# A change to a kernel

A Trainium2 kernel in raw Bass. Each change is traced through the code before it is run; then its result is given, and at the end why.

## The inputs

From the reference program:

~~~python
kernel_name = 'mk_sandwich_d1_jaxref_r4_6e304d'
~~~

The reference program's inputs, by name, type and shape:

~~~text
L0_attn_x: float32 [8, 1024, 256]
L0_attn_norm_w: float32 [256]
L0_attn_in_proj_w: float32 [256, 1024]
L0_attn_conv_w: float32 [512, 1, 4]
L0_attn_conv_b: float32 [512]
L0_attn_A_log: float32 [512, 16]
L0_attn_D: float32 [512]
L0_attn_x_proj_w: float32 [512, 33]
L0_attn_dt_proj_w: float32 [1, 512]
L0_attn_dt_proj_b: float32 [512]
L0_attn_out_proj_w: float32 [512, 256]
L0_ffn_gate_weight: float32 [16, 256]
L0_ffn_e_bias: float32 [16]
L0_ffn_gate_proj: float32 [16, 128, 256]
L0_ffn_up_proj: float32 [16, 128, 256]
L0_ffn_down_proj: float32 [16, 256, 128]
~~~

## The kernel

This version passes the check below. Parts that the changes do not touch are left out, as marked.

~~~python
from contextlib import ExitStack
import numpy as np
import concourse.bass as bass
from concourse import mybir
F32 = mybir.dt.float32
I32 = mybir.dt.int32
ALU = mybir.AluOpType
ACT = mybir.ActivationFunctionType
AX = mybir.AxisListType
P = 128
BATCH, SEQ, DM = (8, 1024, 256)
DI, NS, TAPS = (512, 16, 4)
NE, NG, DE, TOPK, TOPG = (16, 4, 128, 4, 2)
CH = 512
TB = CH // P
KM = DM // P
MT = DI // P
HALVES = SEQ // CH
NC = BATCH * HALVES
SG = 4
CB = P // SG
NSIG = NS // SG
NBETA = P // CB
GPC = MT * NSIG
NGRP = NC * GPC
HIST = TAPS - 1
NH, NTH, NWD = (3, 3, 4)
DVE_CONV = (0, 1)
PE_CONV = (2, 3)
MOFF = 10
LN_EPS, RMS_EPS = (1e-05, 1e-06)
RSQRT_MAGIC = float(1597463007)
assert NSIG == 4 and NBETA == 4 and MT == 4 and NE == GPC and KM == 2 and TB == 4
FILLS = ['b2', 'k2', 'r0', 'r1', 'b3', 'k3', 'z0', 'xp', 'x0', 'x1', 'rt', 'db', 'z1', 'ct', 'z2', 'z3', 'xT0', 'xT1', 'b0', 'b1']
E_FILLS = ('xT0', 'xT1', 'b0', 'b1')
P_FILLS = ('r0', 'r1', 'x0', 'x1', 'rt', 'ct')
FREED_BY = dict(xT0='xT0', xT1='xT1', b0='tap0', b1='tap1', b2='raw2', b3='raw3', k2='tap2', k3='tap3', z0='z0', z1='z1', z2='z2', z3='z3', xp='xd', db='dt', r0='rev0', r1='rev1', x0='x2T0', x1='x2T1', rt='sig', ct='cmT')
def in_e(p):
    return 0 <= p + 2 < NC
def in_f(p):
    return 0 <= p + 1 < NC
def in_p(p):
    return 0 <= p - 1 < NC
def fills_of(p):
    return [f for f in FILLS if (in_e(p) if f in E_FILLS else in_p(p) if f in P_FILLS else in_f(p))]
FILL_NO = {pf: k for k, pf in enumerate([(p, f) for p in range(-2, NC + 1) for f in fills_of(p)])}
FILL_AT = {k: pf for pf, k in FILL_NO.items()}
def rsqrt_names(tag):
    return [f'{tag}_half', f'{tag}_guess'] + [f'{tag}_{s}{n}' for n in range(3) for s in ('a', 'b', 'y')]
class Steps:
    def __init__(self, sem, names):
        self.sem, self.names, self.per = (sem, names, len(names))
        assert len(set(names)) == len(names)
    def at(self, c, name):
        return c * self.per + self.names.index(name) + 1
def sandwich_kernel(nc, x, w_in, w_out, w_gu, w_dn, w_x, w_rt, cols, alog, ebias, consts, sel_dt, out):
    with ExitStack() as ctx:
        def sb(name, shape, dt=F32):
            return ctx.enter_context(nc.sbuf_tensor(name, shape, dt))
        def pb(name):
            return ctx.enter_context(nc.psum_tensor(name, [P, 512], F32))
        def sem(name):
            return ctx.enter_context(nc.semaphore(name))
        def scratch(name, shape):
            return nc.dram_tensor(name, shape, F32, kind='Internal').ap()
        dt_d = scratch('dt_d', (NC * DI, CH))
        dx_d = scratch('dx_d', (NC * DI, CH))
        bc_d = scratch('bc_d', (NC * 2 * NS, CH))
        cm_d = scratch('cm_d', (NC * NE, CH))
        def tokens(t, c):
            return t.rearrange('(c b p) h -> c p b h', b=TB, p=P)[c]
        def channels(t, c):
            return t.rearrange('(c m p) t -> c p m t', m=MT, p=P)[c]
        Win = sb('Win', [P, KM, 2 * DI])
        Wout = sb('Wout', [P, MT, DM])
        Wgu = sb('Wgu', [P, KM, NE, 2 * DE])
        Wdn = sb('Wdn', [P, NWD, DM])
        Wx = sb('Wx', [P, MT, 2 * NS + 1])
        Wrt = sb('Wrt', [P, KM, NE])
        Cols = sb('Cols', [P, MT * (TAPS + 4) + KM])
        A = sb('A', [P, GPC * NBETA])
        Ddiag = sb('Ddiag', [P, MT, P])
        Kdiag = sb('Kdiag', [P, len(PE_CONV) * TAPS, P])
        Ebias = sb('Ebias', [P, TB * NE])
        Cst = sb('Cst', [P, P + CB + NG * NG + TB * NE + P])
        SelDt = sb('SelDt', [2 * NS + 1, P])
        conv_w = Cols[:, 0:MT * TAPS].rearrange('p (m k) -> p m k', m=MT)
        conv_b, dt_w, dt_b, d_col = (Cols[:, MT * (TAPS + k):MT * (TAPS + k + 1)] for k in range(4))
        norm_w = Cols[:, MT * (TAPS + 4):MT * (TAPS + 4) + KM]
        ident = Cst[:, 0:P]
        sel_y = Cst[:, P:P + CB]
        before_g = Cst[:, P + CB:P + CB + NG * NG]
        not_first = Cst[:, P + CB + NG * NG:P + CB + NG * NG + TB * NE]
        to_y = Cst[:, P + CB + NG * NG + TB * NE:]
        xin = sb('xin', [P, TB, DM])
        DX = sb('DX', [P, MT, CH])
        flat = DX[:, :, :].rearrange('p m t -> p (m t)')
        rn = flat[:, 0:TB * DM].rearrange('p (b h) -> p b h', b=TB)
        xT = sb('xT', [P, KM, CH])
        R = flat[:, 0:8 * TB * NE].rearrange('p (k e) -> p k e', k=8)
        my = sb('my', [P, TB, DM])[:, :, :]
        xd = sb('xd', [2 * NS + 1, CH])
        cmT = sb('cmT', [NE, CH])
        XB = sb('XB', [P, MT, HIST + CH])
        dt = XB[:, :, HIST:HIST + CH]
        XC = sb('XC', [P, 2, MT, CH])
        SZ = sb('SZ', [P, 2, MT, CH])
        ln1 = sb('ln1', [P, NC, 2, TB])
        e_s = sb('e_s', [P, 3, TB])
        e_nb = sb('e_nb', [P, TB])
        dtr = sb('dtr', [P, 2, NBETA, CH])
        dxr = sb('dxr', [P, 2, NBETA, CH])
        Bb = sb('Bb', [P, NSIG, CH])
        Cb = sb('Cb', [P, NSIG, CH])
        hs = sb('hs', [P, NH, NBETA, CH])
        carry = sb('carry', [P, GPC * NBETA])
        x1 = sb('x1', [P, 2, TB, DM])
        x2T = sb('x2T', [P, 2, KM, CH])
        p_s = sb('p_s', [P, 3, TB])
        b_s = sb('b_s', [P, 3, TB])
        p_w = sb('p_w', [P, 3, TB])
# ... lines 122 to 124 left out
        comb = sb('comb', [P, TB * NE])
        th = sb('th', [P, NTH, CH])
        cmb = sb('cmb', [P, 2, CH])
        z_s = sb('z_s', [P, 3, TB])
# ... lines 129 to 132 left out
        MY = [pb('MY0'), pb('MY1')]
        e_dve = Steps(sem('e_dve'), ['w1', 'w2', 'rs', 'nbs', 'nbr'])
        n_dve = Steps(sem('n_dve'), rsqrt_names('r'))
        e_act = Steps(sem('e_act'), ['sum', 'nm', 'sq', 'xr'])
        f_act = Steps(sem('f_act'), ['xT0', 'xT1', 'raw0', 'tap0', 'raw1', 'tap1', 'raw2', 'tap2', 'raw3', 'tap3', 'z0', 'silu_x', 'xd', 'dt', 'z1', 'z2', 'z3', 'silu_z'])
        f_dve = Steps(sem('f_dve'), [f'c{k}{m}' for m in DVE_CONV for k in range(HIST)] + ['hist', 'dx'])
        fp_full = sem('fp_full')
        s_u, s_dA, s_h, s_keep, s_c, s_y, y_gate = (sem(k) for k in ('s_u', 's_dA', 's_h', 's_keep', 's_c', 's_y', 'y_gate'))
        route = ['den', 'score', 'sfc', 'ps', 't1', 't2', 'gs', 'ggt', 'geq', 'gq', 'ga', 'gr', 'gm', 'tmp', 'top', 'gt', 'eq', 'ng', 'cs', 'cn', 'ok', 'sel', 'w', 'ws', 'we', 'wr', 'comb']
        p_dve = Steps(sem('p_dve'), ['w1', 'nb', 'x1', 'Bw1'] + rsqrt_names('q') + ['Bnb'] + route)
        p_act = Steps(sem('p_act'), ['xn0', 'xn1', 'rev0', 'rev1', 'nm', 'sq', 'ro', 'sum2', 'nm2', 'sq2', 'x2', 'x2T0', 'x2T1', 'sig', 'cmT'])
        m_g, m_u, m_d, m_th, m_v, m_w, m_a = (sem(k) for k in ('m_g', 'm_u', 'm_d', 'm_th', 'm_v', 'm_w', 'm_a'))
        z_act = Steps(sem('z_act'), ['my', 'nm', 'sq', 'zn'])
        z_dve = Steps(sem('z_dve'), ['w1'] + rsqrt_names('r') + ['nb', 'out'])
        ld_w, ld_w2, w_act, w_dve = (sem(k) for k in ('ld_w', 'ld_w2', 'w_act', 'w_dve'))
        ld_xin = sem('ld_xin')
        ld_x = [sem(f'ld_x{k}') for k in range(2)]
        ld_dt = [sem(f'ld_dt{k}') for k in range(2)]
        ld_dx = [sem(f'ld_dx{k}') for k in range(4)]
        ld_B = [sem(f'ld_B{s}') for s in range(NSIG)]
        ld_C = [sem(f'ld_C{s}') for s in range(NSIG)]
        ld_cm = [sem(f'ld_cm{k}') for k in range(2)]
        ld_wd = [sem(f'ld_wd{k}') for k in range(NWD)]
        st_dt, st_dx, st_xd, st_cm = (sem(k) for k in ('st_dt', 'st_dx', 'st_xd', 'st_cm'))
        st_out = [sem(f'st_out{k}') for k in range(2)]
        block = ctx.enter_context(nc.Block())
        early = [(Cst, consts), (Cols, cols), (Win, w_in), (A, alog), (Wx, w_x), (SelDt, sel_dt)]
        late = [(Wout, w_out), (Wrt, w_rt), (Ebias, ebias), (Wgu, w_gu)]
        def filled(p, f):
            return FILL_NO[p, f] + 1
        def expert_at(G):
            q = G - GPC - MOFF
            return q if 0 <= q < NC * NE else None
        def groups():
            for p in range(-2, NC + 2):
                for g in range(GPC):
                    yield (p, g, p * GPC + g)
        @block.sync
        def _(sp):
            def load_weights(lot, done):
                for t, src in lot:
                    sp.dma_start(t[tuple((slice(None) for _ in src.shape))], src).then_inc(done, 16)
            def load_xin(c):
                if c > 0:
                    sp.wait_ge(fp_full, filled(c - 3, 'xT1'))
                sp.dma_start(xin[:, :, :], tokens(x, c)).then_inc(ld_xin, 16)
            def load_dt(M):
                if M % MT == 0:
                    sp.wait_ge(st_dt, 16 * (M // MT + 1))
                if M >= 2:
                    sp.wait_ge(s_dA, (M - 1) * NSIG * NBETA)
                src = dt_d.rearrange('(M c b) t -> M c (b t)', b=NBETA, c=CB)[M]
                sp.dma_start(dtr[:, M % 2, :, :].rearrange('p b t -> p (b t)'), src.unsqueeze(1).broadcast_to([CB, SG, NBETA * CH])).then_inc(ld_dt[M % 2], 16)
            def load_dx(M, k):
                if M % MT == 0:
                    sp.wait_ge(st_dx, 16 * (M // MT + 1))
                if M >= 2:
                    sp.wait_ge(s_u, (M - 1) * NSIG)
                src = dx_d.rearrange('(M c k b) t -> M k c (b t)', k=2, b=2, c=CB)[M, k]
                sp.dma_start(dxr[:, M % 2, 2 * k:2 * k + 2, :].rearrange('p b t -> p (b t)'), src.unsqueeze(1).broadcast_to([CB, SG, 2 * CH])).then_inc(ld_dx[2 * (M % 2) + k], 16)
            def load_B(c, s):
                if s == 0:
                    sp.wait_ge(st_xd, 16 * (c + 1))
                if c > 0:
                    sp.wait_ge(s_u, c * GPC - NSIG + s + 1)
                src = bc_d.rearrange('(c k s g) t -> c k s g t', c=NC, k=2, s=NSIG)[c, 0, s]
                sp.dma_start(Bb[:, s, :], src.unsqueeze(0).broadcast_to([CB, SG, CH])).then_inc(ld_B[s], 16)
            def load_C(c, s):
                if c > 0:
                    sp.wait_ge(s_c, c * GPC - NSIG + s + 1)
                src = bc_d.rearrange('(c k s g) t -> c k s g t', c=NC, k=2, s=NSIG)[c, 1, s]
                sp.dma_start(Cb[:, s, :], src.unsqueeze(0).broadcast_to([CB, SG, CH])).then_inc(ld_C[s], 16)
            def load_cm(q):
                if q % NE == 0:
                    sp.wait_ge(st_cm, 16 * (q // NE + 1))
                if q >= 2:
                    sp.wait_ge(m_a, q - 1)
                sp.dma_start(cmb[:, q % 2, :], cm_d[q].partition_broadcast(P)).then_inc(ld_cm[q % 2], 16)
            def load_wd(q):
                if q >= NWD:
                    sp.wait_ge(m_d, q - NWD + 1)
                sp.dma_start(Wdn[:, q % NWD, :], w_dn[:, q % NE, :]).then_inc(ld_wd[q % NWD], 16)
            load_xin(0)
            load_weights(early, ld_w)
            for p, g, G in groups():
                c = p + 1
                q = expert_at(G - 1)
                if q is not None:
                    load_cm(q)
                q = expert_at(G)
                if q is not None:
                    load_wd(q)
                if in_f(p):
                    if g == 8:
                        sp.wait_ge(f_act.sem, f_act.at(c, 'xd'))
                        sp.dma_start(bc_d.rearrange('(c r) t -> c r t', c=NC)[c], xd[0:2 * NS, :]).then_inc(st_xd, 16)
                    if g == 10:
                        sp.wait_ge(f_act.sem, f_act.at(c, 'dt'))
                        sp.dma_start(channels(dt_d, c), dt).then_inc(st_dt, 16)
                    if g == 11:
                        sp.wait_ge(f_dve.sem, f_dve.at(c, 'dx'))
                        sp.dma_start(channels(dx_d, c), DX[:, :, :]).then_inc(st_dx, 16)
                if in_p(p) and g == 10:
                    sp.wait_ge(p_act.sem, p_act.at(p - 1, 'cmT'))
                    sp.dma_start(cm_d.rearrange('(c e) t -> c e t', c=NC)[p - 1], cmT[:, :]).then_inc(st_cm, 16)
                if 0 <= p < NC:
                    M = p * MT
                    if g in (4, 8):
                        load_dt(M + g // NSIG + 1)
# ... lines 242 to 274 left out
        def _(pe):
            pe.wait_ge(ld_w, 16 * len(early))
            pe.wait_ge(w_dve, 2)
            def bank_free(p, f):
                k = FILL_NO[p, f]
                if k > 0:
                    p0, f0 = FILL_AT[k - 1]
                    if f0 in P_FILLS:
                        pe.wait_ge(p_act.sem, p_act.at(p0 - 1, FREED_BY[f0]))
                    else:
                        pe.wait_ge(f_act.sem, f_act.at(p0 + (2 if f0 in E_FILLS else 1), FREED_BY[f0]))
            def e_turn(p, q):
                c = p + 2
                bank_free(p, f'xT{q}')
                if q == 0:
                    pe.wait_ge(e_act.sem, e_act.at(c, 'xr'))
                for b in range(TB):
                    mm = pe.transpose(FP[:, b * P:(b + 1) * P], xin[:, b, q * P:(q + 1) * P], ident)
                mm.then_inc(fp_full, 1)
            def f_in(p, f):
                c = p + (2 if f in E_FILLS else 1)
                bank_free(p, f)
                if f == 'b0':
                    pe.wait_ge(f_act.sem, f_act.at(c, 'xT1'))
                c0 = (int(f[1]) + (MT if f[0] == 'z' else 0)) * P
                for q in range(KM):
                    mm = pe.matmul(FP[:, :], Win[:, q, c0:c0 + P], xT[:, q, :], start=q == 0, stop=q == KM - 1)
                mm.then_inc(fp_full, 1)
            def f_conv(p, m):
                c = p + 1
                bank_free(p, f'k{m}')
                pe.wait_ge(f_act.sem, f_act.at(c, f'raw{m}'))
                if m == PE_CONV[0] and c > 0:
                    pe.wait_ge(f_dve.sem, f_dve.at(c - 1, 'hist'))
                for k in range(TAPS):
                    mm = pe.matmul(FP[:, :], Kdiag[:, PE_CONV.index(m) * TAPS + k, :], XB[:, m, k:k + CH], start=k == 0, stop=k == TAPS - 1)
                mm.then_inc(fp_full, 1)
            def f_x(p):
                c = p + 1
                bank_free(p, 'xp')
                pe.wait_ge(f_act.sem, f_act.at(c, 'silu_x'))
                for m in range(MT):
                    mm = pe.matmul(FP[0:2 * NS + 1, :], Wx[:, m, :], XC[:, c % 2, m, :], start=m == 0, stop=m == MT - 1)
                mm.then_inc(fp_full, 1)
            def f_dt(p):
                c = p + 1
                bank_free(p, 'db')
                pe.wait_ge(f_act.sem, f_act.at(c, 'xd'))
                pe.matmul(FP[:, :], SelDt[:, :], xd[:, :], start=True, stop=True).then_inc(fp_full, 1)
            def p_out(p, k):
                c = p - 1
# ... lines 326 to 335 left out
            def p_turn(p, q):
                c = p - 1
                bank_free(p, f'x{q}')
                if q == 0:
                    pe.wait_ge(p_act.sem, p_act.at(c, 'x2'))
                for b in range(TB):
                    mm = pe.transpose(FP[:, b * P:(b + 1) * P], rn[:, b, q * P:(q + 1) * P], ident)
                mm.then_inc(fp_full, 1)
            def p_route(p):
                c = p - 1
                bank_free(p, 'rt')
                pe.wait_ge(p_act.sem, p_act.at(c, 'x2T1'))
                for b in range(TB):
                    for q in range(KM):
                        mm = pe.matmul(FP[:, b * NE:(b + 1) * NE], x2T[:, c % 2, q, b * P:(b + 1) * P], Wrt[:, q, :], start=q == 0, stop=q == KM - 1)
                mm.then_inc(fp_full, 1)
            def p_comb(p):
                c = p - 1
                bank_free(p, 'ct')
                pe.wait_ge(p_dve.sem, p_dve.at(c, 'comb'))
                for b in range(TB):
                    mm = pe.transpose(FP[0:NE, b * P:(b + 1) * P], comb[:, b * NE:(b + 1) * NE], ident)
                mm.then_inc(fp_full, 1)
            def gate(q):
                c, e = divmod(q, NE)
                if e == 0:
                    pe.wait_ge(p_act.sem, p_act.at(c, 'x2T1'))
                if q >= 1:
                    pe.wait_ge(m_v, q)
                for k in range(KM):
                    mm = pe.matmul(Gp[:, :], Wgu[:, k, e, 0:DE], x2T[:, c % 2, k, :], start=k == 0, stop=k == KM - 1)
                mm.then_inc(m_g, 1)
            def up(q):
                c, e = divmod(q, NE)
                if q >= 1:
                    pe.wait_ge(m_w, q)
                for k in range(KM):
                    mm = pe.matmul(Up[:, :], Wgu[:, k, e, DE:2 * DE], x2T[:, c % 2, k, :], start=k == 0, stop=k == KM - 1)
                mm.then_inc(m_u, 1)
            def down(q):
                c, e = divmod(q, NE)
                pe.wait_ge(m_a, q + 1)
                pe.wait_ge(ld_wd[q % NWD], 16 * (q // NWD + 1))
                if e == 0 and c > 0:
                    pe.wait_ge(z_act.sem, z_act.at(c - 1, 'my'))
                for b in range(TB):
                    mm = pe.matmul(MY[b // 2][:, (b % 2) * DM:(b % 2 + 1) * DM], th[:, q % NTH, b * P:(b + 1) * P], Wdn[:, q % NWD, :], start=e == 0 and b % 2 == 0, stop=e == NE - 1 and b % 2 == 1)
                mm.then_inc(m_d, 1)
            def add_states(G):
                c, m, s = (G // GPC, G // NSIG % MT, G % NSIG)
                if s == 0:
                    if G > 0:
                        pe.wait_ge(y_gate, G // NSIG)
                    pe.wait_ge(f_act.sem, f_act.at(c, 'silu_x'))
                    pe.matmul(Y[:, :], Ddiag[:, m, :], XC[:, c % 2, m, :], start=True, stop=False)
                pe.wait_ge(s_c, G + 1)
                for beta in range(NBETA):
                    mm = pe.matmul(Y[beta * CB:(beta + 1) * CB, :], sel_y, hs[:, G % NH, beta, :], start=False, stop=s == NSIG - 1, tile_position=(0, beta * CB))
                mm.then_inc(s_y, 1)
            for p, g, G in groups():
                F, R_ = (in_f(p), in_p(p))
                q = expert_at(G)
                if p == 1 and g == 2:
                    pe.wait_ge(ld_w2, 16 * len(late))
                if 0 <= G - 2 < NGRP:
                    add_states(G - 2)
                if q is not None:
                    gate(q)
                if q is not None:
                    up(q)
                if F and g in (0, 4, 6, 11):
                    f_in(p, {0: 'b2', 4: 'b3', 6: 'z0', 11: 'z3'}[g])
                if F and g in (1, 5):
                    f_conv(p, PE_CONV[g // 4])
                if F and g == 7:
                    f_x(p)
                if F and g == 9:
                    f_dt(p)
                if R_ and g in (2, 3):
                    p_out(p, g - 2)
                if R_ and g == 8:
                    p_turn(p, 1)
                if R_ and g == 10:
                    p_comb(p)
                if in_e(p) and g == 13:
                    e_turn(p, 0)
                if in_e(p) and g in (14, 15):
                    f_in(p, f'b{g - 14}')
                q = expert_at(G - 2)
                if q is not None:
                    down(q)
                if R_ and g == 7:
                    p_turn(p, 0)
                if R_ and g == 8:
                    p_route(p)
                if F and g in (9, 10):
                    f_in(p, f'z{g - 8}')
                if in_e(p) and g == 13:
                    e_turn(p, 1)
        @block.scalar
        def _(act):
            act.wait_ge(ld_w, 16 * len(early))
            act.activation(A[:, :], A[:, :], ACT.Exp).then_inc(w_act, 1)
            act.wait_ge(w_dve, 2)
            def decay(h):
                G, beta = divmod(h, NBETA)
                M = G // NSIG
                if h % (NSIG * NBETA) == 0:
                    act.wait_ge(ld_dt[M % 2], 16 * (M // 2 + 1))
                if h >= 2:
                    act.wait_ge(s_h, h - 1)
                k = h % (GPC * NBETA)
                act.activation(dA[h % 2][:, :], dtr[:, M % 2, beta, :], ACT.Exp, scale=A[:, k:k + 1]).then_inc(s_dA, 1)
            def tanh(q):
                act.wait_ge(m_g, q + 1)
                if q >= NTH:
                    act.wait_ge(m_d, q - NTH + 1)
                act.activation(th[:, q % NTH, :], Gp[:, :], ACT.Tanh, scale=0.5).then_inc(m_th, 1)
            def sums(x, s):
                for b in range(TB):
                    ins = act.activation(x[:, b, :], x[:, b, :], ACT.Copy, accum_out=s[:, 0, b:b + 1])
                return ins
            def squares(x, s, steps, c, n, waste):
                act.wait_ge(steps.sem, steps.at(c, n))
                act.activation(s[:, 2, :], s[:, 0, :], ACT.Copy, scale=-1.0 / DM).then_inc(steps.sem, 1)
                act.wait_ge(steps.sem, steps.at(c, n) + 1)
                for b in range(TB):
                    ins = act.activation(waste[b], x[:, b, :], ACT.Square, bias=s[:, 2, b:b + 1], accum_out=s[:, 1, b:b + 1])
                return ins
            dx_half = [flat[:, (TB + b) * DM:(TB + b + 1) * DM] for b in range(TB)]
            xb_half = [XB[:, b // 2, HIST + b % 2 * DM:HIST + (b % 2 + 1) * DM] for b in range(TB)]
            def e_sums(c):
                act.wait_ge(ld_xin, 16 * (c + 1))
                sums(xin, e_s).then_inc(e_act.sem, 1)
            def e_squares(c):
                if c >= 2:
                    act.wait_ge(st_dx, 16 * min(c - 1, NC))
                squares(xin, e_s, e_act, c, 'sum', dx_half).then_inc(e_act.sem, 1)
            def e_norm(c):
                act.wait_ge(e_dve.sem, e_dve.at(c, 'nbr'))
                for b in range(TB):
                    ins = act.activation(xin[:, b, :], xin[:, b, :], ACT.Identity, scale=ep_w[:, 1, 2 * TB + b:2 * TB + b + 1], bias=e_nb[:, b:b + 1])
                ins.then_inc(e_act.sem, 1)
            def e_xT(p, q):
                act.wait_ge(fp_full, filled(p, f'xT{q}'))
                act.activation(xT[:, q, :], FP[:, :], ACT.Copy).then_inc(f_act.sem, 1)
            def f_b(p, m):
                c = p + (2 if m in DVE_CONV else 1)
                act.wait_ge(fp_full, filled(p, f'b{m}'))
                if m == 0 and c > 0:
                    act.wait_ge(f_dve.sem, f_dve.at(c - 1, 'dx'))
                    act.wait_ge(st_dt, 16 * c)
                act.activation(XB[:, m, HIST:], FP[:, :], ACT.Copy).then_inc(f_act.sem, 1)
                if m in DVE_CONV:
                    if c >= 2:
                        act.wait_ge(s_y, (c - 2) * GPC + m * NSIG + 1)
                    act.activation(XC[:, c % 2, m, :], FP[:, :], ACT.Identity, scale=conv_w[:, m, HIST:HIST + 1], bias=conv_b[:, m:m + 1]).then_inc(f_act.sem, 1)
            def f_tap(p, m):
                c = p + 1
                act.wait_ge(fp_full, filled(p, f'k{m}'))
                if c >= 2:
                    act.wait_ge(s_y, (c - 2) * GPC + m * NSIG + 1)
                act.activation(XC[:, c % 2, m, :], FP[:, :], ACT.Identity, bias=conv_b[:, m:m + 1]).then_inc(f_act.sem, 1)
            def f_z(p, m):
                c = p + 1
                act.wait_ge(fp_full, filled(p, f'z{m}'))
                act.activation(SZ[:, c % 2, m, :], FP[:, :], ACT.Copy).then_inc(f_act.sem, 1)
            def f_silu(p):
                c = p + 1
                act.wait_ge(f_dve.sem, f_dve.at(c, f'c{HIST - 1}{DVE_CONV[-1]}'))
                act.wait_ge(f_act.sem, f_act.at(c, f'tap{PE_CONV[-1]}'))
                act.activation(XC[:, c % 2, :, :], XC[:, c % 2, :, :], ACT.Silu).then_inc(f_act.sem, 1)
            def f_silu_z(p):
                c = p + 1
                act.wait_ge(f_act.sem, f_act.at(c, 'z3'))
                act.activation(SZ[:, c % 2, :, :], SZ[:, c % 2, :, :], ACT.Silu).then_inc(f_act.sem, 1)
            def f_xd(p):
                c = p + 1
                act.wait_ge(fp_full, filled(p, 'xp'))
                if c > 0:
                    act.wait_ge(st_xd, 16 * c)
                act.activation(xd[:, :], FP[0:2 * NS + 1, :], ACT.Copy).then_inc(f_act.sem, 1)
            def f_softplus(p):
                c = p + 1
                act.wait_ge(fp_full, filled(p, 'db'))
                act.wait_ge(f_dve.sem, f_dve.at(c, 'hist'))
                for m in range(MT):
                    ins = act.activation(dt[:, m, :], FP[:, :], ACT.Softplus, scale=dt_w[:, m:m + 1], bias=dt_b[:, m:m + 1])
                ins.then_inc(f_act.sem, 1)
            def keep_ends(G):
                k = G % GPC * NBETA
                act.wait_ge(s_h, (G + 1) * NBETA)
                act.activation(carry[:, k:k + NBETA], hs[:, G % NH, :, CH - 1], ACT.Copy).then_inc(s_keep, 1)
            def p_xn(p, k):
                c = p - 1
                if k == 0:
                    act.wait_ge(ld_x[c % 2], 16 * (c // 2 + 1))
                    act.wait_ge(e_dve.sem, e_dve.at(c, 'nbr'))
                    act.wait_ge(st_dx, 16 * min(p + 1, NC))
                for b in (2 * k, 2 * k + 1):
                    ins = act.activation(rn[:, b, :], x1[:, c % 2, b, :], ACT.Identity, scale=ln1[:, c, 0, b:b + 1], bias=ln1[:, c, 1, b:b + 1])
                ins.then_inc(p_act.sem, 1)
            def p_rev(p, k):
                act.wait_ge(fp_full, filled(p, f'r{k}'))
                for b in (2 * k, 2 * k + 1):
                    ins = act.activation(rn[:, b, :], FP[:, b % 2 * DM:(b % 2 + 1) * DM], ACT.Copy, accum_out=p_s[:, 0, b:b + 1])
                ins.then_inc(p_act.sem, 1)
            def p_squares(p):
                act.wait_ge(e_act.sem, e_act.at(min(p + 2, NC - 1), 'sq'))
                squares(rn, p_s, p_act, p - 1, 'rev1', dx_half).then_inc(p_act.sem, 1)
            def p_sums2(p):
                act.wait_ge(p_dve.sem, p_dve.at(p - 1, 'x1'))
                sums(x1[:, (p - 1) % 2, :, :], b_s).then_inc(p_act.sem, 1)
            def p_squares2(p):
                squares(x1[:, (p - 1) % 2, :, :], b_s, p_act, p - 1, 'sum2', dx_half).then_inc(p_act.sem, 1)
            def p_ro(p):
                c = p - 1
                act.wait_ge(p_dve.sem, p_dve.at(c, 'nb'))
                for b in range(TB):
                    ins = act.activation(rn[:, b, :], rn[:, b, :], ACT.Identity, scale=ep_w[:, 1, b:b + 1], bias=p_nb[:, b:b + 1])
                ins.then_inc(p_act.sem, 1)
            def p_x2(p):
                c = p - 1
                act.wait_ge(p_dve.sem, p_dve.at(c, 'Bnb'))
                for b in range(TB):
                    ins = act.activation(rn[:, b, :], x1[:, c % 2, b, :], ACT.Identity, scale=p_w[:, 1, b:b + 1], bias=p_nb[:, b:b + 1])
                ins.then_inc(p_act.sem, 1)
            def p_x2T(p, k):
                c = p - 1
                act.wait_ge(fp_full, filled(p, f'x{k}'))
                if k == 0 and c >= 2:
                    act.wait_ge(m_u, (c - 1) * NE)
                act.activation(x2T[:, c % 2, k, :], FP[:, :], ACT.Copy).then_inc(p_act.sem, 1)
            def p_sig(p):
                c = p - 1
                act.wait_ge(fp_full, filled(p, 'rt'))
                act.activation(R[:, 0, :], FP[:, 0:TB * NE], ACT.Exp, scale=-1.0).then_inc(p_act.sem, 1)
            def p_cmT(p):
                act.wait_ge(fp_full, filled(p, 'ct'))
                if p >= 2:
                    act.wait_ge(st_cm, 16 * (p - 1))
                act.activation(cmT[:, :], FP[0:NE, :], ACT.Copy).then_inc(p_act.sem, 1)
            def z_my(c):
                p = c + 2
                act.wait_ge(m_d, (c + 1) * NE)
                if c > 0:
                    act.wait_ge(z_dve.sem, z_dve.at(c - 1, 'out'))
                for b in range(TB):
                    ins = act.activation(my[:, b, :], MY[b // 2][:, b % 2 * DM:(b % 2 + 1) * DM], ACT.Copy, accum_out=z_s[:, 0, b:b + 1])
                ins.then_inc(z_act.sem, 1)
            def z_squares(c):
                act.wait_ge(st_dt, 16 * min(c + 4, NC))
                act.wait_ge(f_dve.sem, f_dve.at(min(c + 3, NC - 1), 'dx'))
                squares(my, z_s, z_act, c, 'my', xb_half).then_inc(z_act.sem, 1)
            def z_norm(c):
                act.wait_ge(z_dve.sem, z_dve.at(c, 'nb'))
                for b in range(TB):
                    ins = act.activation(my[:, b, :], my[:, b, :], ACT.Identity, scale=z_w[:, 1, b:b + 1], bias=z_nb[:, b:b + 1])
                ins.then_inc(z_act.sem, 1)
            for p, g, G in groups():
                F, R_ = (in_f(p), in_p(p))
                q = expert_at(G)
                if 0 <= p < NC:
                    decay(G * NBETA + 2)
                    decay(G * NBETA + 3)
                if R_ and g in (3, 4):
                    p_rev(p, g - 3)
                if R_ and g == 4:
                    p_squares(p)
                if R_ and g == 8:
                    p_x2T(p, 0)
                if R_ and g == 9:
                    p_sig(p)
                if F and g in (10, 11):
                    f_z(p, g - 9)
                if in_e(p) and g == 14:
                    e_xT(p, 1)
                if g == 12 and 0 <= p - 2 < NC:
                    z_squares(p - 2)
                if 0 <= G + 1 < NGRP:
                    decay((G + 1) * NBETA)
                    decay((G + 1) * NBETA + 1)
                if q is not None:
                    tanh(q)
                if 0 <= p < NC and p % HALVES < HALVES - 1:
                    keep_ends(G)
                if F and g in (0, 4):
                    f_b(p, 2 + g // 4)
                if F and g in (1, 5):
                    f_tap(p, PE_CONV[g // 4])
                if R_ and g in (0, 1):
                    p_xn(p, g)
                if 0 <= p + 2 < NC and g == 2:
                    e_sums(p + 2)
                if 0 <= p + 2 < NC and g == 3:
                    e_squares(p + 2)
                if R_ and g == 5:
                    p_sums2(p)
                    p_squares2(p)
                if R_ and g == 4:
                    p_ro(p)
                if F and g in (6, 11):
# ... lines 638 to 662 left out
        @block.gpsimd
        def _(pool):
            def weigh(q):
                pool.wait_ge(m_w, q + 1)
                pool.wait_ge(ld_cm[q % 2], 16 * (q // 2 + 1))
                pool.tensor_tensor(th[:, q % NTH, :], th[:, q % NTH, :], cmb[:, q % 2, :], ALU.mult).then_inc(m_a, 1)
            def read_out(G):
                c, m, s = (G // GPC, G // NSIG % MT, G % NSIG)
                if m == 0:
                    pool.wait_ge(ld_C[s], 16 * (c + 1))
                if c % HALVES < HALVES - 1:
                    pool.wait_ge(s_keep, c // HALVES * GPC + G % GPC + 1)
                else:
                    pool.wait_ge(s_h, (G + 1) * NBETA)
                pool.tensor_tensor(hs[:, G % NH, :, :], hs[:, G % NH, :, :], Cb[:, s, :].unsqueeze(1).broadcast_to([P, NBETA, CH]), ALU.mult).then_inc(s_c, 1)
            for p, g, G in groups():
                if 0 <= G < NGRP:
                    pool.wait_ge(s_u, G + 1)
                q = expert_at(G - 2)
                if q is not None:
                    weigh(q)
                if 0 <= G - 1 < NGRP:
                    read_out(G - 1)
        @block.vector
        def _(dve):
            dve.wait_ge(ld_w, 16 * len(early))
            for q in range(KM):
                dve.tensor_scalar(Win[:, q, :], Win[:, q, :], norm_w[:, q:q + 1], None, ALU.mult)
            for m in range(MT):
                dve.tensor_scalar(Ddiag[:, m, :], to_y, d_col[:, m:m + 1], None, ALU.mult)
            for m in PE_CONV:
                for k in range(TAPS):
                    dve.tensor_scalar(Kdiag[:, PE_CONV.index(m) * TAPS + k, :], ident, conv_w[:, m, k:k + 1], None, ALU.mult)
            dve.memset(XB[:, :, 0:HIST], 0.0).then_inc(w_dve, 1)
            dve.wait_ge(w_act, 1)
            dve.tensor_scalar(A[:, :], A[:, :], -1.0, None, ALU.mult).then_inc(w_dve, 1)
            dve.wait_ge(w_dve, 2)
            def newton(steps, c, tag, w):
                v, y, a = (w[:, 0, :], w[:, 1, :], w[:, 2, :])
                dve.tensor_scalar(a.bitcast(I32), v.bitcast(I32), 1, None, ALU.logical_shift_right).then_inc(steps.sem, 1)
                dve.wait_ge(steps.sem, steps.at(c, f'{tag}_half'))
                dve.tensor_scalar(y.bitcast(I32), a.bitcast(I32), -1.0, RSQRT_MAGIC, ALU.mult, ALU.add).then_inc(steps.sem, 1)
                for n in range(3):
                    dve.wait_ge(steps.sem, steps.at(c, f'{tag}_guess' if n == 0 else f'{tag}_y{n - 1}'))
                    dve.scalar_tensor_tensor(out=a, in0=y, scalar=-0.5, in1=y, op0=ALU.mult, op1=ALU.mult).then_inc(steps.sem, 1)
                    dve.wait_ge(steps.sem, steps.at(c, f'{tag}_a{n}'))
# ... lines 709 to 712 left out
            def variance(steps, s, w):
                dve.tensor_scalar(w[:, 0, 0:TB], s[:, 1, :], 1.0 / DM, LN_EPS, ALU.mult, ALU.add).then_inc(steps.sem, 1)
            def shift(steps, nb, s, w):
                dve.tensor_tensor(nb[:, :], s[:, 2, :], w[:, 1, 0:TB], ALU.mult).then_inc(steps.sem, 1)
            def e_var(c):
                dve.wait_ge(e_act.sem, e_act.at(c, 'sq'))
                if c > 0:
                    dve.wait_ge(e_act.sem, e_act.at(c - 1, 'xr'))
                dve.tensor_scalar(ep_w[:, 0, TB:2 * TB], e_s[:, 1, :], 1.0 / DM, LN_EPS, ALU.mult, ALU.add).then_inc(e_dve.sem, 1)
                dve.tensor_scalar(ep_w[:, 0, 2 * TB:3 * TB], e_s[:, 1, :], (1.0 + RMS_EPS) / DM, LN_EPS * RMS_EPS, ALU.mult, ALU.add).then_inc(e_dve.sem, 1)
            def e_scale(c):
                rs, rr = (ep_w[:, 1, k * TB:(k + 1) * TB] for k in (1, 2))
                dve.tensor_scalar(ln1[:, c, 0, :], rs, 1.0, None, ALU.mult).then_inc(e_dve.sem, 1)
                dve.tensor_tensor(ln1[:, c, 1, :], e_s[:, 2, :], rs, ALU.mult).then_inc(e_dve.sem, 1)
                dve.tensor_tensor(e_nb[:, :], e_s[:, 2, :], rr, ALU.mult).then_inc(e_dve.sem, 1)
            def ep_newton(k, c0, c1):
                newton(n_dve, k, 'r', ep_w[:, :, c0:c1])
            def conv(p, m):
                c = p + 1
                dve.wait_ge(f_act.sem, f_act.at(c, f'tap{m}'))
                if m == DVE_CONV[0] and c > 0:
                    dve.wait_ge(f_dve.sem, f_dve.at(c - 1, 'hist'))
                xc = XC[:, c % 2, m, :]
                for k in range(HIST):
                    if k > 0:
                        dve.wait_ge(f_dve.sem, f_dve.at(c, f'c{k - 1}{m}'))
                    dve.scalar_tensor_tensor(out=xc, in0=XB[:, m, k:k + CH], scalar=conv_w[:, m, k:k + 1], in1=xc, op0=ALU.mult, op1=ALU.add).then_inc(f_dve.sem, 1)
            def keep_history(p):
                c = p + 1
                dve.wait_ge(f_dve.sem, f_dve.at(c, f'c{HIST - 1}{DVE_CONV[-1]}'))
                dve.wait_ge(fp_full, filled(p, f'k{PE_CONV[-1]}'))
                if c % HALVES < HALVES - 1:
                    dve.tensor_scalar(XB[:, :, 0:HIST], XB[:, :, CH:CH + HIST], 1.0, None, ALU.mult).then_inc(f_dve.sem, 1)
                else:
                    dve.memset(XB[:, :, 0:HIST], 0.0).then_inc(f_dve.sem, 1)
            def f_dx(p):
                c = p + 1
                dve.wait_ge(f_act.sem, f_act.at(c, 'dt'))
                if in_p(p):
                    dve.wait_ge(p_dve.sem, p_dve.at(p - 1, 'comb'))
                dve.tensor_tensor(DX[:, :, :], dt, XC[:, c % 2, :, :], ALU.mult).then_inc(f_dve.sem, 1)
            def inputs(G):
                c, M, s = (G // GPC, G // NSIG, G % NSIG)
                if s == 0:
                    for k in range(2):
                        dve.wait_ge(ld_dx[2 * (M % 2) + k], 16 * (M // 2 + 1))
                if M % MT == 0:
                    dve.wait_ge(ld_B[s], 16 * (c + 1))
                if G >= NH:
                    dve.wait_ge(s_y, G - NH + 1)
                dve.tensor_tensor(hs[:, G % NH, :, :], dxr[:, M % 2, :, :], Bb[:, s, :].unsqueeze(1).broadcast_to([P, NBETA, CH]), ALU.mult).then_inc(s_u, 1)
            def scan(G, beta):
                c, h = (G // GPC, G * NBETA + beta)
                k = G % GPC * NBETA + beta
                if beta == 0:
                    dve.wait_ge(s_u, G + 1)
                first = 0.0
                if c % HALVES:
                    if beta == 0:
                        dve.wait_ge(s_keep, c // HALVES * GPC + G % GPC + 1)
                    first = carry[:, k:k + 1]
                dve.wait_ge(s_dA, h + 1)
                hv = hs[:, G % NH, beta, :]
                dve.tensor_tensor_scan(hv, dA[h % 2][:, :], hv, first, ALU.mult, ALU.add).then_inc(s_h, 1)
            def y_out(G):
                c, m = (G // GPC, G // NSIG % MT)
                dve.wait_ge(s_y, G + 1)
                if m == 0:
                    dve.wait_ge(f_act.sem, f_act.at(c, 'silu_z'))
                dve.tensor_tensor(SZ[:, c % 2, m, :], Y[:, :], SZ[:, c % 2, m, :], ALU.mult).then_inc(y_gate, 1)
            def p_var(p):
                dve.wait_ge(p_act.sem, p_act.at(p - 1, 'sq'))
                variance(p_dve, p_s, ep_w)
            def p_scale(p):
                shift(p_dve, p_nb, p_s, ep_w)
            def p_x1(p):
                c = p - 1
                dve.wait_ge(p_act.sem, p_act.at(c, 'ro'))
                dve.tensor_tensor(x1[:, c % 2, :, :], rn, x1[:, c % 2, :, :], ALU.add).then_inc(p_dve.sem, 1)
            def p_scale2(p):
                c = p - 1
                dve.wait_ge(p_act.sem, p_act.at(c, 'sq2'))
                variance(p_dve, b_s, p_w)
                dve.wait_ge(p_dve.sem, p_dve.at(c, 'Bw1'))
                newton(p_dve, c, 'q', p_w)
                shift(p_dve, p_nb, b_s, p_w)
            NGB = TB * NG
# ... lines 800 to 815 left out
            def route_groups(p):
                c = p - 1
                def done(name):
                    dve.wait_ge(p_dve.sem, p_dve.at(c, name))
                dve.wait_ge(p_act.sem, p_act.at(c, 'sig'))
                dve.tensor_scalar(den, den, 1.0, None, ALU.add).then_inc(p_dve.sem, 1)
                done('den')
                dve.reciprocal(score, den).then_inc(p_dve.sem, 1)
                done('score')
                dve.tensor_tensor(sfc, score, Ebias[:, :], ALU.add).then_inc(p_dve.sem, 1)
                done('sfc')
                dve.tensor_tensor(hi, q4[:, :, 0:2], q4[:, :, 2:4], ALU.max)
                dve.tensor_tensor(pair, q4[:, :, 0:2], q4[:, :, 2:4], ALU.add).then_inc(p_dve.sem, 1)
                done('ps')
                dve.tensor_tensor(ta, hi[:, :, 0], hi[:, :, 1], ALU.add).then_inc(p_dve.sem, 1)
                dve.tensor_tensor(tb, pair[:, :, 0], pair[:, :, 1], ALU.max).then_inc(p_dve.sem, 1)
                done('t2')
                dve.tensor_tensor(gs, ta, tb, ALU.max).then_inc(p_dve.sem, 1)
                done('gs')
                dve.tensor_tensor(gg, g_j, g_i, ALU.is_gt).then_inc(p_dve.sem, 1)
                dve.tensor_tensor(ge, g_j, g_i, ALU.is_equal).then_inc(p_dve.sem, 1)
                done('geq')
                dve.tensor_tensor(ge, ge, bg, ALU.mult).then_inc(p_dve.sem, 1)
                done('gq')
                dve.tensor_tensor(gg, gg, ge, ALU.add).then_inc(p_dve.sem, 1)
                done('ga')
                dve.tensor_reduce(gr, misc.rearrange('p (g j) -> p g j', j=NG), AX.X, ALU.add).then_inc(p_dve.sem, 1)
                done('gr')
                dve.tensor_scalar(gm, gr, float(TOPG), None, ALU.is_lt).then_inc(p_dve.sem, 1)
            def route_experts(p):
                c = p - 1
                def done(name):
                    dve.wait_ge(p_dve.sem, p_dve.at(c, name))
                done('gm')
                dve.tensor_tensor(t4, q4, gm.unsqueeze(2).broadcast_to([P, NGB, NE // NG]), ALU.mult).then_inc(p_dve.sem, 1)
                done('tmp')
                for b in range(TB):
                    ins = dve.max(top8[:, b, :], tmp[:, b * NE:(b + 1) * NE])
                ins.then_inc(p_dve.sem, 1)
                done('top')
                dve.tensor_tensor(per_b(gt), per_b(tmp), wide(fourth), ALU.is_gt).then_inc(p_dve.sem, 1)
                dve.tensor_tensor(per_b(eq), per_b(tmp), wide(fourth), ALU.is_equal).then_inc(p_dve.sem, 1)
                done('eq')
                dve.tensor_reduce(ng, per_b(gt), AX.X, ALU.add).then_inc(p_dve.sem, 1)
                dve.tensor_tensor_scan(cs, not_first, eq, 0.0, ALU.mult, ALU.add).then_inc(p_dve.sem, 1)
                done('cs')
                dve.tensor_tensor(per_b(cs), per_b(cs), wide(ng), ALU.add).then_inc(p_dve.sem, 1)
                done('cn')
                dve.scalar_tensor_tensor(out=eq, in0=cs, scalar=TOPK + 0.5, in1=eq, op0=ALU.is_lt, op1=ALU.mult).then_inc(p_dve.sem, 1)
                done('ok')
                dve.tensor_tensor(sel, gt, eq, ALU.add).then_inc(p_dve.sem, 1)
                done('sel')
                dve.tensor_tensor(sel, sel, score, ALU.mult).then_inc(p_dve.sem, 1)
                done('w')
                dve.tensor_reduce(ws, per_b(sel), AX.X, ALU.add).then_inc(p_dve.sem, 1)
                done('ws')
                dve.tensor_scalar(ws, ws, 1e-20, None, ALU.add).then_inc(p_dve.sem, 1)
                done('we')
                dve.reciprocal(wr, ws).then_inc(p_dve.sem, 1)
                if c > 0:
                    dve.wait_ge(fp_full, filled(p - 1, 'ct'))
                done('wr')
                dve.scalar_tensor_tensor(out=per_b(comb[:, :]), in0=per_b(sel), scalar=0.5, in1=wide(wr), op0=ALU.mult, op1=ALU.mult).then_inc(p_dve.sem, 1)
            def expert_gate(q):
                dve.wait_ge(m_th, q + 1)
                dve.scalar_tensor_tensor(out=th[:, q % NTH, :], in0=th[:, q % NTH, :], scalar=1.0, in1=Gp[:, :], op0=ALU.add, op1=ALU.mult).then_inc(m_v, 1)
            def expert_up(q):
                dve.wait_ge(m_u, q + 1)
                dve.wait_ge(m_v, q + 1)
                dve.tensor_tensor(th[:, q % NTH, :], Up[:, :], th[:, q % NTH, :], ALU.mult).then_inc(m_w, 1)
            def z_scale(c):
                dve.wait_ge(z_act.sem, z_act.at(c, 'sq'))
                variance(z_dve, z_s, z_w)
                dve.wait_ge(z_dve.sem, z_dve.at(c, 'w1'))
                newton(z_dve, c, 'r', z_w)
                shift(z_dve, z_nb, z_s, z_w)
            def z_out(c):
                dve.wait_ge(z_act.sem, z_act.at(c, 'zn'))
                dve.tensor_tensor(x1[:, c % 2, :, :], my, x1[:, c % 2, :, :], ALU.add).then_inc(z_dve.sem, 1)
            for p, g, G in groups():
                F, R_ = (in_f(p), in_p(p))
                S = 0 <= p < NC
                q = expert_at(G - 1)
                if q is not None:
                    expert_gate(q)
                if S:
                    scan(G, 0)
                if q is not None:
                    expert_up(q)
                if S:
                    for beta in range(1, NBETA):
                        scan(G, beta)
                if g != 9 and G % NSIG == 1 and 0 <= G - 2 < NGRP:
                    y_out(G - 2)
                if R_ and g == 5:
                    p_x1(p)
                if F and g in (2, 3):
                    conv(p, g - 2)
                if g == 4 and (R_ or 0 <= p + 2 < NC):
                    c0, c1 = (0 if R_ else TB, 3 * TB if 0 <= p + 2 < NC else TB)
                    if 0 <= p + 2 < NC:
                        e_var(p + 2)
                    if R_:
                        p_var(p)
                        dve.wait_ge(p_dve.sem, p_dve.at(p - 1, 'w1'))
                    if 0 <= p + 2 < NC:
                        dve.wait_ge(e_dve.sem, e_dve.at(p + 2, 'w2'))
                    ep_newton(p + 2, c0, c1)
                    if R_:
                        p_scale(p)
# ... lines 926 to 944 left out
def kernel(**inputs):
# ... lines 946 to 949 left out
    eye = np.eye(P, dtype=np.float32)
    order = list(range(1, 2 * NS + 1)) + [0]
    gate = g['ffn_gate_proj'].transpose(2, 0, 1)
    up = g['ffn_up_proj'].transpose(2, 0, 1)
    alog = g['attn_A_log'].reshape(MT, CB, NBETA, NSIG, SG).transpose(1, 4, 0, 3, 2).reshape(P, GPC * NBETA)
    col = lambda a: tiles(a.reshape(DI, 1))[:, :, 0]
    conv = tiles(g['attn_conv_w'].reshape(DI, TAPS)).reshape(P, MT * TAPS)
    j_ = np.arange(NG)
    y_order = np.arange(P).reshape(CB, NBETA).T.reshape(-1)
    all_y = (np.arange(MT)[:, None] * P + y_order[None, :]).reshape(-1)
    w_in = np.concatenate([g['attn_in_proj_w'][:, :DI], g['attn_in_proj_w'][:, DI:][:, all_y]], axis=1)
    w_out = g['attn_out_proj_w'][all_y]
    before_g = (j_[None, :] < j_[:, None]).astype(np.float32).reshape(1, -1)
    not_first = np.tile((np.arange(NE) > 0).astype(np.float32), TB).reshape(1, -1)
    sel_dt = np.zeros((2 * NS + 1, P), np.float32)
    sel_dt[2 * NS] = 1.0
    arrays = dict(x=np.ascontiguousarray(g['attn_x'].reshape(BATCH * SEQ, DM)), w_in=tiles(w_in), w_out=tiles(w_out), w_gu=tiles(np.concatenate([gate, up], axis=2)), w_dn=np.ascontiguousarray(g['ffn_down_proj'].transpose(2, 0, 1)), w_x=tiles(g['attn_x_proj_w'][:, order]), w_rt=tiles(np.ascontiguousarray(g['ffn_gate_weight'].T)), cols=np.concatenate([conv, col(g['attn_conv_b']), col(g['attn_dt_proj_w']), col(g['attn_dt_proj_b']), col(g['attn_D']), tiles(g['attn_norm_w'].reshape(DM, 1))[:, :, 0]], axis=1), alog=alog, ebias=np.broadcast_to(np.tile(g['ffn_e_bias'], TB), (P, TB * NE)), consts=np.concatenate([eye, np.repeat(np.eye(CB, dtype=np.float32), SG, axis=0), np.broadcast_to(before_g, (P, NG * NG)), np.broadcast_to(not_first, (P, TB * NE)), eye[:, y_order]], axis=1), sel_dt=sel_dt)
    nc = bacc.Bacc('TRN2', target_bir_lowering=False, num_devices=1, dynamic_dma_scratch_size=1024)
    feed, args = ({}, [])
    for name, a in arrays.items():
        a = np.ascontiguousarray(a)
        feed[f'in_{name}'] = a
        args.append(nc.dram_tensor(f'in_{name}', a.shape, mybir.dt.from_np(a.dtype), kind='ExternalInput').ap())
    o = nc.dram_tensor('out_0', (BATCH * SEQ, DM), F32, kind='ExternalOutput').ap()
    sandwich_kernel(nc, *args, o)
    r = run_bass_kernel_spmd(nc, [feed], core_ids=[0])
    return r.results[0]['out_0'].reshape(BATCH, SEQ, DM)
~~~

## The check

Each version is built for the chip and then run in the instruction-level simulator with its race detector on. The run must end, and the outputs must be finite and agree with the reference within bounds. A version can fail by a data race, a semaphore race, a deadlock, NaN or inf, wrong values, a read of memory that it has not written, or a refusal by the build. The simulator fills memory that was never written with NaN and refuses most reads of bytes that still belong to an earlier tile. The race detector takes semaphore waits and drains, with what follows from them, as order. Queue order serves between TensorE's matmuls and transposes, except in the row-tile case below; on another engine it does not order a compute instruction's write after an earlier compute instruction's read, whatever the distance. It also counts as data races, when nothing orders them, two engines on one PSUM bank and 32-partition quadrant, reads included; two matmuls from different row tiles of one tiling mode into one bank and quadrant; and two Pool instructions in which different Q7 cores both read or both write the same 16 partitions, the cores being counted from each operand's start partition. A wait on an engine's compute instruction covers its earlier compute instructions. Most reads of SBUF or PSUM bytes last written under another tensor's name are refused, padding included.

## Change 1, to the kernel above

~~~diff
--- before.py
+++ after.py
@@ -28,6 +28,7 @@
 DVE_CONV = (0, 1)
 PE_CONV = (2, 3)
 MOFF = 10
+LATE2 = GPC - MOFF
 LN_EPS, RMS_EPS = (1e-05, 1e-06)
 RSQRT_MAGIC = float(1597463007)
 assert NSIG == 4 and NBETA == 4 and MT == 4 and NE == GPC and KM == 2 and TB == 4
@@ -160,9 +161,14 @@
         late = [(Wout, w_out), (Wrt, w_rt), (Ebias, ebias), (Wgu, w_gu)]
         def filled(p, f):
             return FILL_NO[p, f] + 1
-        def expert_at(G):
-            q = G - GPC - MOFF
-            return q if 0 <= q < NC * NE else None
+        slots = {GPC + MOFF + q: [q] for q in range(NC * NE)}
+        last = GPC * (NC - 1) + MOFF
+        for G in range(last, last + NE):
+            slots[G] = []
+        for e in range(NE):
+            slots[last + (e // 2 if e < 2 * LATE2 else e - LATE2)].append((NC - 2) * NE + e)
+        def experts_at(G):
+            return slots.get(G, [])
         def groups():
             for p in range(-2, NC + 2):
                 for g in range(GPC):
@@ -216,11 +222,9 @@
             load_weights(early, ld_w)
             for p, g, G in groups():
                 c = p + 1
-                q = expert_at(G - 1)
-                if q is not None:
+                for q in experts_at(G - 1):
                     load_cm(q)
-                q = expert_at(G)
-                if q is not None:
+                for q in experts_at(G):
                     load_wd(q)
                 if in_f(p):
                     if g == 8:
@@ -394,15 +398,14 @@
                 mm.then_inc(s_y, 1)
             for p, g, G in groups():
                 F, R_ = (in_f(p), in_p(p))
-                q = expert_at(G)
+                now = experts_at(G)
                 if p == 1 and g == 2:
                     pe.wait_ge(ld_w2, 16 * len(late))
                 if 0 <= G - 2 < NGRP:
                     add_states(G - 2)
-                if q is not None:
-                    gate(q)
-                if q is not None:
-                    up(q)
+                if now:
+                    gate(now[0])
+                    up(now[0])
                 if F and g in (0, 4, 6, 11):
                     f_in(p, {0: 'b2', 4: 'b3', 6: 'z0', 11: 'z3'}[g])
                 if F and g in (1, 5):
@@ -421,8 +424,7 @@
                     e_turn(p, 0)
                 if in_e(p) and g in (14, 15):
                     f_in(p, f'b{g - 14}')
-                q = expert_at(G - 2)
-                if q is not None:
+                for q in experts_at(G - 2):
                     down(q)
                 if R_ and g == 7:
                     p_turn(p, 0)
@@ -432,6 +434,9 @@
                     f_in(p, f'z{g - 8}')
                 if in_e(p) and g == 13:
                     e_turn(p, 1)
+                if len(now) == 2:
+                    gate(now[1])
+                    up(now[1])
         @block.scalar
         def _(act):
             act.wait_ge(ld_w, 16 * len(early))
@@ -594,10 +599,11 @@
                 ins.then_inc(z_act.sem, 1)
             for p, g, G in groups():
                 F, R_ = (in_f(p), in_p(p))
-                q = expert_at(G)
                 if 0 <= p < NC:
                     decay(G * NBETA + 2)
                     decay(G * NBETA + 3)
+                if len(experts_at(G - 1)) == 2:
+                    tanh(experts_at(G - 1)[1])
                 if R_ and g in (3, 4):
                     p_rev(p, g - 3)
                 if R_ and g == 4:
@@ -615,8 +621,8 @@
                 if 0 <= G + 1 < NGRP:
                     decay((G + 1) * NBETA)
                     decay((G + 1) * NBETA + 1)
-                if q is not None:
-                    tanh(q)
+                if experts_at(G):
+                    tanh(experts_at(G)[0])
                 if 0 <= p < NC and p % HALVES < HALVES - 1:
                     keep_ends(G)
                 if F and g in (0, 4):
@@ -678,8 +684,7 @@
             for p, g, G in groups():
                 if 0 <= G < NGRP:
                     pool.wait_ge(s_u, G + 1)
-                q = expert_at(G - 2)
-                if q is not None:
+                for q in experts_at(G - 2):
                     weigh(q)
                 if 0 <= G - 1 < NGRP:
                     read_out(G - 1)
@@ -895,16 +900,22 @@
             for p, g, G in groups():
                 F, R_ = (in_f(p), in_p(p))
                 S = 0 <= p < NC
-                q = expert_at(G - 1)
-                if q is not None:
-                    expert_gate(q)
+                done = experts_at(G - 1)
+                if done:
+                    expert_gate(done[0])
                 if S:
                     scan(G, 0)
-                if q is not None:
-                    expert_up(q)
+                if done:
+                    expert_up(done[0])
                 if S:
-                    for beta in range(1, NBETA):
-                        scan(G, beta)
+                    scan(G, 1)
+                    scan(G, 2)
+                if len(done) == 2:
+                    expert_gate(done[1])
+                if S:
+                    scan(G, 3)
+                if len(done) == 2:
+                    expert_up(done[1])
                 if g != 9 and G % NSIG == 1 and 0 <= G - 2 < NGRP:
                     y_out(G - 2)
                 if R_ and g == 5:
~~~

### Trace

1. Hunks in the diff's order.
 - A constant `LATE2 = GPC - MOFF` = 6 is added.
 - `expert_at` becomes the table `slots`/`experts_at`, which may give two experts for a group; chunk `NC - 2` = 14 is packed differently.
 - Sync: `load_cm` for all experts of G-1 and `load_wd` for all of G (cmb slots q%2, Wdn slots q%4; ld_cm, ld_wd, m_a, m_d).
 - TensorE: `gate`/`up` of `now[0]` at the old place, `down` for every expert of G-2, and `gate`/`up` of `now[1]` at the end of the group (Gp, Up, MY; m_g, m_u, m_d, m_v, m_w).
 - ScalarE: `tanh` of the second expert of G-1 after two decays, `tanh` of the first of G at the old place (th slots q%3, m_th).
 - Pool: `weigh` for all experts of G-2 (m_a).
 - VectorE: gate/up of `done[0]` around scan 0, gate/up of `done[1]` around scan 3 (m_v, m_w).

2. The table. `slots` starts as G = 26+q for q = 0..255. `last` = 16*15+10 = 250, and groups 250..265 are emptied; they held q = 224..239, which is exactly chunk 14. Refill: e = 0..11 go to 250 + e//2, so 250:[224,225], 251:[226,227], 252:[228,229], 253:[230,231], 254:[232,233], 255:[234,235]. e = 12..15 go to 256..259 with q = 236..239. Groups 260..265 stay empty and q = 240 stays at 266. Every expert occurs once, in rising order, so cumulative counts keep their meaning.

3. First trips and a middle one. q = 0 sits at G = 26 and q = 100 at G = 126, one per group as before. With one expert, the second-expert branches do nothing; scans 1, 2, 3 keep their order. Up to G = 249 the streams equal the former ones.

4. Sync at the seam. At G = 250, `load_wd(224)` and `load_wd(225)` wait for m_d >= 221 and 222. `down(221)` (slot 247) is issued by TensorE in group 249, so both can pass. At G = 251, `load_cm(224)` waits for st_cm >= 240, stored at p = 15, g = 10, that is G = 250, and m_a >= 223; `load_cm(225)` waits for m_a >= 224, from `weigh(223)` in Pool group 251, whose cm load was issued in Sync group 250. `load_wd(227)` waits for m_d >= 224, which `down(223)` in TensorE group 251 gives. Each buffer is reused only after its consumer. Lines 242 to 274 hold further Sync loads and are left out.

5. Does one Gp bank survive two gates per group? `gate(q)` has `pe.wait_ge(m_v, q)`, so Gp is overwritten only after `expert_gate(q-1)` read it, and that waited for `tanh(q-1)` through m_th >= q. That protects the bank, and it also makes TensorE stop at gate(q) until tanh(q-1) has run. Up has the same shape through m_w. No collision comes from these.

6. VectorE and ScalarE in group 251. VectorE runs `expert_gate(224)`, scan 0, `expert_up(224)`, scans 1 and 2, `expert_gate(225)`. ScalarE runs decay(1006), needing s_h >= 1005 (scan(251,0)), decay(1007), needing s_h >= 1006 (scan(251,1)), then tanh(225). Scan(251,2) needs s_dA >= 1007, given by decay(1006). tanh(225) also needs m_g >= 226 and m_d >= 225-3+1 = 223. `gate(225)` is at the end of TensorE group 250, held by m_v >= 225, met by `expert_gate(224)`. m_d 223 comes from `down(222)`, slot 248, issued in TensorE group 250 before that tail. This trip gets through.

7. The next trip: can tanh(227) run? Expert 227 is the second of slot 251, so it is issued in ScalarE group 252 after decay(1010) and decay(1011). Those need scan(252,0) and scan(252,1), which do not depend on tanh(227). Then `act.wait_ge(m_d, q - NTH + 1)` with NTH = 3 asks m_d >= 225. m_d rises by one per `down`, in order, so `down(224)` must complete. Expert 224 is in slot 250, and `for q in experts_at(G - 2): down(q)` issues it in TensorE group 252.

8. What stands before `down(224)` in TensorE group 252? `now` = [228,229], and `gate(now[0])` and `up(now[0])` come before the down loop. `gate(228)` waits for m_v >= 228, so `expert_gate(227)` must be done. That is the second expert of VectorE group 252 and starts with `dve.wait_ge(m_th, q + 1)`, here m_th >= 228, which only `tanh(227)` can complete: m_th rises once per tanh.

9. Could any other stream break this? The chain is tanh(227) waits for down(224); down(224) is behind gate(228) on TensorE; gate(228) waits for expert_gate(227); expert_gate(227) waits for tanh(227). The waits sit in in-order instruction streams; the Trainium skill's TensorE page allows LDWEIGHTS to be pulled ahead, but matmuls start in program order, so down(224) cannot overtake gate(228). m_v, m_th and m_d have one producer each, and no timing adds a count. In the one-per-group form, tanh(227) would need a down issued two groups earlier than the gate(228) that depends on it, so that cycle did not exist.

10. Remaining places. `weigh(224)`, `weigh(225)` in Pool group 252 have m_w 225 and 226 from VectorE group 251, so Pool reaches them; this does not help, as the stop is on TensorE's queue. The first `down` of chunk 14 still waits for z_act 'my' of chunk 13, and `start` at e == 0 is unchanged, so MY accumulation is untouched. Operands, shapes and engines are the old ones; no space is added. Only the order moved, so the build has nothing new to refuse among the instructions.

11. Weighing. No unordered access was found in groups 250 and 251 before the stop, and values are not reached. The cycle of steps 7 to 9 is certain on every schedule: ScalarE stands at m_d >= 225, TensorE at m_v >= 228, VectorE at m_th >= 228. The run is expected to stop in group 252 without ending.

Verdict before the run: it deadlocks (chance of passing: 2 in 100).

### Result

The version deadlocked.

~~~text
DeadlockException: Deadlock detected!
simulate(): machine quiescent with 24 timeline(s) still parked — deadlock:
  Core 0: PE waits for DVE, DVE waits for ACT, ACT waits for PE.
  Core 0: PE is stuck at I-7887 (Matmult, kernel.py:370): m_v (Sem119) is 227 and must be >= 228. DVE I-22125 (TensorScalarPtr, kernel.py:886) would add 1, but DVE is stuck at it; 28 more instructions would add to it.
  Core 0: DVE is stuck at I-22125 (TensorScalarPtr, kernel.py:886): m_th (Sem118) is 227 and must be >= 228. ACT I-13423 (Activation, kernel.py:458) would add 1, but ACT is stuck at it; 28 more instructions would add to it.
  Core 0: ACT is stuck at I-13423 (Activation, kernel.py:458): m_d (Sem117) is 224 and must be >= 225. PE I-7898 (Matmult, kernel
~~~

## Trying a fix

Steps 7 to 9 found this fault. PE I-7887, `gate(228)`, has m_v 227 of 228. DVE I-22125, `expert_gate(227)`, has m_th 227 of 228. ACT I-13423, `tanh(227)`, has m_d 224 of 225. A repair must issue `down(224)` before `gate(228)`; reordering costs no SBUF, unlike a larger `NTH`.

~~~diff
--- before.py
+++ after.py
@@ -404,4 +404,6 @@
                 if 0 <= G - 2 < NGRP:
                     add_states(G - 2)
+                for q in experts_at(G - 2):
+                    down(q)
                 if now:
                     gate(now[0])
@@ -425,6 +427,4 @@
                 if in_e(p) and g in (14, 15):
                     f_in(p, f'b{g - 14}')
-                for q in experts_at(G - 2):
-                    down(q)
                 if R_ and g == 7:
                     p_turn(p, 0)
~~~

`down` of slot G-2 needs `weigh` in Pool group G, fed by VectorE group G-1 and by loads of earlier Sync groups, so neither it nor the following `gate` closes a cycle. This holds up to `tanh(235)` in group 256, which needs `down(232)`. `z_my` must precede the printed `z_squares` of group 12, so the first `down` of a chunk is reachable. Left-out placements remain the main risk; no count or space changes. Chance of passing: 88 in 100.

The patched version passed the check.

The run confirms that issuing the downs first removes the cycle and that the left-out placements admit it; the patched version was not run on a chip. The word "must" in the try is too strong: with `NTH` at 4, `tanh(227)` would ask only for `m_d` >= 224, which the message shows as reached, so a fourth `th` slot would also open this cycle, at the cost of SBUF. The patch cures the fault and keeps the packing. It gives up an overlap: in every group that holds both, single ones included, `gate(now[0])` and `up(now[0])` now stand behind `down`, which waits for Pool. Groups without a packed pair nearby did not need this. The printed code shows no other place to mend.

## Why change 1 failed

The rule that decides the case is that in-order streams must not close a cycle of semaphore waits; it comes from the code's waits. Before the change, `gate(228)` came in TensorE group 254, two groups after `down(224)`, so the three `th` slots sufficed. A chip would hang too: the Trainium skill's "Debugging Trainium Hangs" names unsatisfiable semaphore waits as a cause, and its TensorE page keeps matmuls in program order.

The trace in hindsight. The forecast was right, and steps 7 to 9 decided it; the counts match the message, and through the table they place the stop in group 252. Step 10's claim that Pool reaches its weighs needs `inputs(252)`, whose call is not printed. The failing run bears that part out: VectorE stopped at `expert_gate(227)`, behind `scan(252, 0)`, which had waited for `s_u` at 253. The printed `z_squares(13)` in ScalarE group 252 also needs `z_my(13)` before it, so that call stands in an earlier group. The patched version completes with both.

To carry over. When a schedule packs more items into one group, recheck each ring-buffer wait at every packed item (here the second pair was the first to fail): the freeing instruction must not be queued behind one that depends on the item now waiting for the slot.
